# A change to a kernel

A Trainium2 kernel in raw Bass. Each change is traced through the code before it is run; then its result is given, and at the end why.

## The inputs

The reference program's inputs, by name, type and shape:

~~~text
x: float32 [32, 128, 128]
ctx_1024: float32 [32, 128, 128]
L0_xattn_Wq: float32 [128, 128]
L0_xattn_bq: float32 [128]
L0_xattn_Wk: float32 [128, 128]
L0_xattn_bk: float32 [128]
L0_xattn_Wv: float32 [128, 128]
L0_xattn_bv: float32 [128]
L0_xattn_Wo: float32 [128, 128]
L0_xattn_bo: float32 [128]
L0_ffn_Win: float32 [128, 64]
L0_ffn_bin_: float32 [64]
L0_ffn_W1: float32 [64, 16]
L0_ffn_b1: float32 [64, 16]
L0_ffn_W2: float32 [64, 16]
L0_ffn_b2: float32 [64]
L0_ffn_Wout: float32 [64, 128]
L0_ffn_bout: float32 [128]
L1_xattn_ln_gamma: float32 [128]
L1_xattn_ln_beta: float32 [128]
L1_xattn_w_q: float32 [128, 1024]
L1_xattn_w_kv: float32 [128, 2048]
L1_xattn_w_out: float32 [1024, 128]
L1_xattn_b_out: float32 [128]
L1_xattn_gate: float32 [1]
L1_ffn_Wg: float32 [128, 8]
L1_ffn_bg: float32 [8]
L1_ffn_W1: float32 [8, 128, 512]
L1_ffn_b1: float32 [8, 512]
L1_ffn_W2: float32 [8, 512, 128]
L1_ffn_b2: float32 [8, 128]
~~~

## The kernel

This version passes the check below. Parts that the changes do not touch are left out, as marked.

~~~python
from contextlib import ExitStack
import concourse.bass as bass
from concourse import mybir
F32 = mybir.dt.float32
F32R = mybir.dt.float32r
I32 = mybir.dt.int32
U32 = mybir.dt.uint32
ALU = mybir.AluOpType
ACT = mybir.ActivationFunctionType
AX_X = mybir.AxisListType.X
P = 128
B = 32
J = 4
G = B // J
N = J * P
TOPK = 32
BLANK = -3.0e38
M, INNER = 64, 16
HT = M * INNER // P
HEADS, DH = 16, 64
QUADS = HEADS // 4 * J
E, HID = 8, 512
HC = HID // P
LN_EPS = 1e-5
GATE_EPS = 1e-12
LEAD = 1
A_PH, B_PH, C_PH, D_PH = range(4)
class Own:
    def __init__(self, eng, sem):
        self.eng, self.sem, self.base, self.n, self.i, self.per = eng, sem, 0, 0, 0, 0
    def round(self, i, per):
        self.i, self.per, self.n = i, per, 0
    def end_round(self):
        assert self.n == self.per, f"{self.n} marks in a round, {self.per} said"
    def end_loop(self, rounds):
        self.base += rounds * self.per
        self.i, self.per, self.n = 0, 0, 0
    def did(self, ins):
        ins.then_inc(self.sem, 1)
        self.n += 1
        return self.n
    def after(self, k=None):
        k = self.n if k is None else k
        self.eng.wait_ge(self.sem, self.i * self.per + (self.base + k))
    def after_apart(self, gone_by):
        self.after()
        self.eng.sem_inc(gone_by, 1)
def build(nc, t, out):
    with ExitStack() as ctx:
        def sb(name, shape, dt=F32):
            return ctx.enter_context(nc.sbuf_tensor(name, shape, dt))
        def sem(name):
            return ctx.enter_context(nc.semaphore(name))
# ... lines 54 to 65 left out
        nwt = sb("nwt", [P, 5, J])
        hid = sb("hid", [P, 8, N])
# ... lines 68 to 111 left out
        vp = sb("vp", [P, 2, HEADS * P])
        qp = sb("qp", [P, HEADS, N // 2])
        pr = hid[:, 0:3, :]
        pt = hid[:, 3:5, :]
        nmax = sb("nmax", [P, 3, 4])
        psum_ = sb("psum_", [P, 3, 4])
        prec = sb("prec", [P, 3, 4])
        w1hi = sb("w1hi", [P, E * HID], F32R)
        w1lo = sb("w1lo", [P, E * HID], F32R)
        w2e = sb("w2e", [P, E * HC, P])
        wg = sb("wg", [P, E])
        bg = sb("bg", [P, E])
        b2e = sb("b2e", [E, P])
        iota = sb("iota", [P, E])
        iota_i = sb("iota_i", [P, E], I32)
        lg = sb("lg", [P, J, E])
        lmax = sb("lmax", [P, J])
        ge = sb("ge", [P, J, E])
        gs = sb("gs", [P, J])
        gr = sb("gr", [P, J])
        g8 = sb("g8", [P, J, 8])
        gi = sb("gi", [P, J, 8], U32)
        gif = sb("gif", [P, J, 8])
        gm = sb("gm", [P, 2, J, E])
        gw = sb("gw", [P, J, E])
        gT = ctx_raw[0:E, :]
        acc = c32
        vflat = vp[:, :, :].rearrange("p j n -> p (j n)")
        wq_raw = vflat[:, 0:1024]
        wkv_raw = vflat[:, 1024:3072]
        wo_raw = vflat[:, 3072:4096].rearrange("p (a n) -> p a n", n=P)
        w1_raw = vflat[:, 0:4096]
        qflat = qp[:, :, :].rearrange("p h n -> p (h n)")
        wT = [qflat[:, 1024 * k:1024 * (k + 1)].rearrange("p (a n) -> p a n", n=P) for k in range(3)]
        w1b = qflat[:, 3072:4096]
        eflat = w2e[:, :, :].rearrange("p a n -> p (a n)")
        wz32 = eflat[:, 0:1024]
        woutrep = eflat[:, 1024:2048].rearrange("p (k n) -> p k n", n=P)
        ps = ctx.enter_context(nc.psum_tensor("ps", [P, 8, N], F32))
        ld_w0 = sem("ld_w0")
        ld_rows = sem("ld_rows")
        ld_w = sem("ld_w")
        ld_e = sem("ld_e")
        ld_x = sem("ld_x")
        ld_ctx = sem("ld_ctx")
        ident_ok = sem("ident_ok")
        pool_own = sem("pool_own")
        dve_own = sem("dve_own")
        act_own = sem("act_own")
        gone_by = sem("gone_by")
# ... lines 162 to 164 left out
        xn_ok = sem("xn_ok")
        xn_turned = sem("xn_turned")
        x32_ok = sem("x32_ok")
        xsplit_ok = sem("xsplit_ok")
        ctx_turned = sem("ctx_turned")
        ctxA_ok = sem("ctxA_ok")
        x_done = [sem(f"x_done{p}") for p in range(3)]
        a_q, a_k, a_v, a_s, a_t, a_o = map(sem, ("a_q", "a_k", "a_v", "a_s", "a_t", "a_o"))
        a_qe, a_ke, a_ve, a_se, a_te = map(sem, ("a_qe", "a_ke", "a_ve", "a_se", "a_te"))
        a_first = sem("a_first")
        a_exp = sem("a_exp")
        a_p = sem("a_p")
        b_z, b_ra, b_rv, b_o = map(sem, ("b_z", "b_ra", "b_rv", "b_o"))
        c_fed, c_qe, c_ve, c_s, c_max = map(sem, ("c_fed", "c_qe", "c_ve", "c_s", "c_max"))
        c_exp, c_norm, c_t, c_te, c_pv = map(sem, ("c_exp", "c_norm", "c_t", "c_te", "c_pv"))
        c_csplit, c_c32 = sem("c_csplit"), sem("c_c32")
        d_lg, d_lgs, d_ex, d_gate, d_gt, d_gte, d_b2, d_init = map(
            sem, ("d_lg", "d_lgs", "d_ex", "d_gate", "d_gt", "d_gte", "d_b2", "d_init"))
        d_l1, d_g, d_l2, d_comb, d_store = map(sem, ("d_l1", "d_g", "d_l2", "d_comb", "d_store"))
        SIGNALS = {
            "pe": (xn_turned, ctx_turned, a_q, a_k, a_v, a_s, a_t, a_o, b_z, b_o, c_fed, c_s, c_t, c_pv, d_lg, d_gt, d_b2, d_l1, d_l2),
            "act": (x32_ok, ctxA_ok, a_qe, a_ke, a_ve, a_se, a_te, a_exp, b_ra, c_qe, c_exp, c_te, d_ex, d_g),
            "dve": (xn_ok, xsplit_ok, a_first, a_p, b_rv, c_ve, c_max, c_norm, c_csplit, d_lgs, d_gate, d_gte, d_init, d_comb, *x_done),
            "pool": (c_c32,),
        }
        def start(eng, who):
            for s in SIGNALS[who]:
                eng.sem_inc(s, LEAD)
        NW0, NROWS, NLW = 4, 23, 3
        def grp(a, i):
            return a[:, bass.ds(i, 1), :].rearrange("p a n -> p (a n)")
        def blk(a, j):
            return a[:, P * j:P * (j + 1)]
        def bank(b):
            return ps[:, b, :]
        def groups(eng, step):
            with eng.Fori(0, G - 1) as i:
                step(i, False)
            step(G - 1, True)
        FEEDS = []
# ... lines 205 to 208 left out
        NF = len(FEEDS)
        def q_before(f):
            return sum(kind == "q" for kind, _, _ in FEEDS[:f])
        def four_heads(w, s):
            return w[:, :].rearrange("p (g a o n) -> p g a o n", g=2, a=4, o=2)[:, s % 4 // 2, :, s % 2, :]
        TURN, CTURN = 7, 6
        block = ctx.enter_context(nc.Block())
        @block.sync
        def _(sp):
# ... lines 218 to 220 left out
            def row(a):
                return a.rearrange("(a n) -> a n", a=1)
# ... lines 223 to 249 left out
            wo4 = t["L0_ffn_Wout"].rearrange("(k q) n -> q k n", k=HT)
            for q in range(P // INNER):
                sp.dma_start(woutrep[INNER * q:INNER * (q + 1), :, :],
                             wo4[q:q + 1, :, :].to_broadcast([INNER, HT, P])).then_inc(ld_w, 16)
            sp.dma_start(wq_raw, t["L1_xattn_w_q"]).then_inc(ld_w, 16)
            sp.dma_start(wkv_raw, t["L1_xattn_w_kv"]).then_inc(ld_w, 16)
            sp.dma_start(wo_raw, t["L1_xattn_w_out"].rearrange("(a p) n -> p a n", p=P)).then_inc(ld_w, 16)
            sp.wait_ge(set_dve, 12)
            sp.dma_start(w1_raw.rearrange("p (e h) -> p e h", e=E), t["L1_ffn_W1"].rearrange("e p h -> p e h")).then_inc(ld_e, 16)
            sp.dma_start(w2e[:, :, :].rearrange("p (e c) n -> p e c n", e=E),
                         t["L1_ffn_W2"].rearrange("e (c p) n -> p e c n", p=P)).then_inc(ld_e, 16)
            out_v = out.rearrange("(g j) t d -> t g j d", j=J)
            with sp.Fori(0, G) as i:
                sp.wait_ge(d_comb, LEAD + E * i + E)
                sp.dma_start(out_v[:, bass.ds(i, 1), :, :].rearrange("t a j d -> t (a j) d"),
                             acc[:, :].rearrange("p (j d) -> p j d", j=J)).then_inc(d_store, 16)
            sp.wait_ge(d_store, 16 * LEAD + 16 * G)
        NROWS += 1
        NLW += P // INNER
        @block.gpsimd
        def _(pool):
# ... lines 271 to 291 left out
            with pool.Fori(0, G - 1) as i:
                for j in range(J):
                    pool.wait_ge(c_s, LEAD + QUADS * i + 4 * j + 4)
                    pool.tensor_copy(blk(c32, j), blk(grp(ctxT_all, i + 1), j)).then_inc(c_c32, 1)
        @block.tensor
        def _(pe):
            start(pe, "pe")
            def turn(dst, src, n=P, mark=None):
                ins = pe.transpose(dst, src, ident[0:n, 0:n])
                if mark is not None:
                    ins.then_inc(mark, 1)
            def split_mm(dst, wh, wl, ah, al, mark=None):
                pe.matmul(dst, wh, ah, start=True, stop=False)
                pe.matmul(dst, wh, al, start=False, stop=False)
                ins = pe.matmul(dst, wl, ah, start=False, stop=True)
                if mark is not None:
                    ins.then_inc(mark, 1)
            def turn_x(n):
                pe.wait_ge(xn_ok, LEAD + n + 1)
                pe.wait_ge(x32_ok, LEAD + n)
                for j in range(J):
                    turn(blk(bank(TURN), j), blk(xn, j), mark=xn_turned if j == J - 1 else None)
            def turn_ctx(i):
                pe.wait_ge(ld_ctx, 16 * i + 16)
                pe.wait_ge(ctxA_ok, LEAD + 2 * i)
                for j in range(J):
                    turn(blk(bank(CTURN), j), blk(ctx_raw, j), mark=ctx_turned if j == J - 1 else None)
# ... lines 319 to 394 left out
            def b_step(i, last):
                n = G * B_PH + i
                pe.wait_ge(xsplit_ok, LEAD + i + 1)
                for k in range(HT):
                    s, per = (b_ra, b_rv)[k % 2], HT // 2
                    pe.wait_ge(s, LEAD + per * i + (k // 2 - 1 if k >= 4 else 0))
                    w = slice(P * k, P * (k + 1))
                    split_mm(bank(k % 4), wzhi[:, w], wzlo[:, w], xhi[:, :], xlo[:, :], mark=b_z)
                pe.wait_ge(b_ra, LEAD + 4 * i + 4)
                pe.wait_ge(b_rv, LEAD + 4 * i + 4)
                pe.wait_ge(x_done[B_PH], LEAD + J * i)
                for j in range(J):
                    for k in range(HT):
                        ins = pe.matmul(blk(bank(4 + j // 2), j % 2), blk(hid[:, k, :], j), w2o[:, k, :],
                                        start=(k == 0), stop=(k == HT - 1))
                    if j % 2:
                        ins.then_inc(b_o, 1)
                    if j == 1:
                        turn_x(n + 1)
# ... lines 414 to 417 left out
            def c_step(i, last):
                n = G * C_PH + i
                def feed_bank(f):
                    if f < 2:
                        pe.wait_ge(c_ve, LEAD + QUADS * i)
                        pe.wait_ge(c_qe, LEAD + 16 * i)
                    else:
                        kind, s, a = FEEDS[f - 2]
                        if kind == "q":
                            pe.wait_ge(c_qe, LEAD + 16 * i + q_before(f - 2) + 1)
                        else:
                            pe.wait_ge(c_ve, LEAD + QUADS * i + s + 1)
                    return bank(4 + f % 2)
                def feed_q(f):
                    b = feed_bank(f)
                    _, s, a = FEEDS[f]
                    c = slice(0, N // 2) if s < 8 else slice(N // 2, N)
                    for k in range(2):
                        h = 4 * (s % 4) + 2 * a + k
                        w = slice(P * h, P * (h + 1))
                        split_mm(b[:, N // 2 * k:N // 2 * (k + 1)], mhi[:, w], mlo[:, w], xhi[:, c], xlo[:, c],
                                 mark=c_fed if k else None)
                def feed_v(f):
                    b = feed_bank(f)
                    _, s, _ = FEEDS[f]
                    j, q = s // 4, s % 4
                    if q == 0:
                        pe.wait_ge(c_csplit, LEAD + J * i + j + 1)
                    w = slice(N * q, N * (q + 1))
                    split_mm(b, blk(chi, j), blk(clo, j), vohi[:, w], volo[:, w], mark=c_fed)
                def scores(s):
                    j, q = s // 4, s % 4
                    if q == 0:
                        pe.wait_ge(c_c32, LEAD + J * i + j + 1)
                    if j % 2 == 0:
                        pe.wait_ge(c_qe, LEAD + 16 * i + 8 * (j // 2) + 2 * q + 2)
                    pe.wait_ge(c_exp, LEAD + QUADS * i + max(s - 2, 0))
                    for a in range(4):
                        ins = pe.matmul(blk(bank(s % 3), a), blk(qp[:, 4 * q + a, :], j % 2), blk(c32, j),
                                        start=True, stop=True)
                    ins.then_inc(c_s, 1)
                def turn_p(s):
                    pe.wait_ge(c_norm, LEAD + QUADS * i + s + 1)
                    pe.wait_ge(c_te, LEAD + QUADS * i + s)
                    for a in range(4):
                        turn(blk(bank(3), a), blk(pr[:, s % 3, :], a), mark=c_t if a == 3 else None)
                def attend(s):
                    j, q = s // 4, s % 4
                    pe.wait_ge(c_te, LEAD + QUADS * i + s + 1)
                    pe.wait_ge(c_ve, LEAD + QUADS * i + s + 1)
                    if q == 0:
                        pe.wait_ge(x_done[C_PH], LEAD + J * i + j)
                    for a in range(4):
                        h = 4 * q + a
                        ins = pe.matmul(bank(6)[:, 0:P], blk(pt[:, s % 2, :], a), blk(vp[:, j % 2, :], h),
                                        start=(h == 0), stop=(h == HEADS - 1))
                    ins.then_inc(c_pv, 1)
                pe.wait_ge(xsplit_ok, LEAD + G + i + 1)
                for s in range(QUADS + 3):
                    if s < QUADS:
# ... lines 478 to 485 left out
                    if s == (15 if last else 9):
                        turn_x(n + 1)
            pe.wait_ge(x_done[B_PH], LEAD + B)
            groups(pe, c_step)
            def d_step(i, last):
                n = G * D_PH + i
                def layer1(e):
                    for c in range(HC):
                        if e == 0:
                            pe.wait_ge(d_g, LEAD + E * HC * i)
                        else:
                            pe.wait_ge(d_g, LEAD + E * HC * i + HC * (e - 1) + c + 1)
                        w = slice(HID * e + P * c, HID * e + P * (c + 1))
                        split_mm(bank(c), w1hi[:, w], w1lo[:, w], xhi[:, :], xlo[:, :], mark=d_l1)
                def layer2(e):
                    pe.wait_ge(d_g, LEAD + E * HC * i + HC * (e + 1))
                    pe.wait_ge(d_comb, LEAD + E * i + max(e - 1, 0))
                    for j in range(J):
                        for c in range(HC):
                            ins = pe.matmul(blk(bank(4 + e % 2), j), blk(hid[:, HC * (e % 2) + c, :], j),
                                            w2e[:, HC * e + c, :], start=(c == 0), stop=(c == HC - 1))
                    ins.then_inc(d_l2, 1)
                pe.wait_ge(x32_ok, LEAD + n + 1)
                pe.wait_ge(d_init, LEAD + i)
                for j in range(J):
                    ins = pe.matmul(bank(6)[:, E * j:E * (j + 1)], blk(x32, j), wg[:, :], start=True, stop=True)
                ins.then_inc(d_lg, 1)
                pe.wait_ge(xsplit_ok, LEAD + 2 * G + i + 1)
                for s in range(E + 1):
                    if s < E:
                        layer1(s)
                    if s == 2:
                        pe.wait_ge(d_gate, LEAD + i + 1)
                        for j in range(J):
                            ins = pe.transpose(bank(6)[0:E, P * j:P * (j + 1)], gw[:, j, :], ident[:, :])
                        ins.then_inc(d_gt, 1)
                    if s >= 1:
                        layer2(s - 1)
                    if s == 2:
                        pe.wait_ge(d_gte, LEAD + i + 1)
                        for j in range(J):
                            ins = pe.matmul(blk(bank(6), j), gT[:, P * j:P * (j + 1)], b2e[:, :], start=True, stop=True)
                        ins.then_inc(d_b2, 1)
                    if s == 6 and not last:
                        turn_x(n + 1)
            pe.wait_ge(x_done[C_PH], LEAD + B)
            pe.wait_ge(c_te, LEAD + QUADS * G)
            groups(pe, d_step)
        @block.scalar
        def _(act):
            start(act, "act")
            def empty_turn(n, aff, *freed):
                act.wait_ge(xn_turned, LEAD + n + 1)
                for s, v in freed:
                    act.wait_ge(s, LEAD + v)
                if aff:
                    act.activation(x32[:, :], bank(TURN), ACT.Identity, scale=cols[:, VC + 2:VC + 3],
                                   bias=cols[:, VC + 3:VC + 4]).then_inc(x32_ok, 1)
                else:
                    act.activation(x32[:, :], bank(TURN), ACT.Copy).then_inc(x32_ok, 1)
            def empty_ctx(i):
                act.wait_ge(ctx_turned, LEAD + i + 1)
                act.wait_ge(a_v, LEAD + i)
                act.wait_ge(a_k, LEAD + i)
                act.activation(ctxA, bank(CTURN), ACT.Copy).then_inc(ctxA_ok, 1)
                act.activation(grp(ctxT_all, i), bank(CTURN), ACT.Copy).then_inc(ctxA_ok, 1)
            act.wait_ge(set_pe, 1)
            act.activation(w0T[:, :, :].rearrange("p a n -> p (a n)"), bank(0)[:, 0:3 * P], ACT.Copy).then_inc(set_act, 1)
            act.wait_ge(set_pe, 2)
            act.activation(cols[:, 0:B1C + 32], bank(1)[:, 0:B1C + 32], ACT.Copy).then_inc(set_act, 1)
            act.wait_ge(ld_rows, 16 * NROWS)
            act.activation(tgate[:, :], gate[:, :], ACT.Tanh).then_inc(act_own, 1)
            for s in range(6):
                act.wait_ge(set_pe, 4 + s)
                act.activation(wT[s // 2][:, 4 * (s % 2):4 * (s % 2) + 4, :].rearrange("p a n -> p (a n)"),
                               bank(3 + s % 3), ACT.Copy).then_inc(set_act, 1)
            act.wait_ge(act_own, 1)
            for s in range(8):
                act.wait_ge(set_pe, 10 + s)
                src = bank(3 + s % 3).rearrange("p (a n) -> p a n", n=P)
                if s < 4:
                    act.activation(four_heads(mhi, s), src, ACT.Copy, scale=-1.0 / 8).then_inc(act_own, 1)
                else:
                    act.activation(four_heads(vohi, s), src, ACT.Copy, scale=tgate[:, 0:1]).then_inc(act_own, 1)
            act.wait_ge(set_pe, 3)
            act.activation(wvo[:, :], blk(bank(2), 0), ACT.Copy).then_inc(set_act, 1)
            def a_front(i):
                act.wait_ge(a_q, LEAD + i + 1)
                act.wait_ge(a_s, LEAD + i)
                act.activation(qA, bank(0), ACT.Identity, bias=cols[:, VC:VC + 1]).then_inc(a_qe, 1)
                act.wait_ge(a_k, LEAD + i + 1)
                act.activation(kA, bank(1), ACT.Identity, bias=cols[:, VC + 1:VC + 2]).then_inc(a_ke, 1)
            def scores_out(i):
                act.wait_ge(a_s, LEAD + i + 1)
                act.activation(sA, bank(3), ACT.Copy, scale=P ** -0.5).then_inc(a_se, 1)
            def values_out(i):
                act.wait_ge(a_v, LEAD + i + 1)
                act.wait_ge(a_o, LEAD + i)
                act.activation(vA, bank(2), ACT.Copy).then_inc(a_ve, 1)
            def a_step(i, last):
                if last:
                    empty_turn(i + 1, False, (a_q, i + 1))
                else:
                    empty_turn(i + 1, False, (a_q, i + 1))
                    empty_ctx(i + 1)
                    a_front(i + 1)
                act.wait_ge(a_first, LEAD + i + 1)
                act.wait_ge(a_se, LEAD + i + 1)
                act.wait_ge(a_t, LEAD + i)
# ... lines 595 to 601 left out
                act.wait_ge(a_o, LEAD + i)
                act.activation(ptA, bank(4), ACT.Copy).then_inc(a_te, 1)
                if not last:
                    values_out(i + 1)
            empty_turn(0, False)
            empty_ctx(0)
            a_front(0)
            scores_out(0)
            values_out(0)
            groups(act, a_step)
            act.wait_ge(ld_e, 32)
            act.activation(w1hi[:, :], w1_raw, ACT.Copy).then_inc(act_own, 1)
            def b_step(i, last):
                n = G * B_PH + i
                act.wait_ge(b_o, LEAD + 2 * i)
                for k in range(0, HT, 2):
                    act.wait_ge(b_z, LEAD + HT * i + k + 1)
                    act.activation(hid[:, k, :], bank(k % 4), ACT.Relu, bias=cols[:, CC + k:CC + k + 1]).then_inc(b_ra, 1)
                empty_turn(n + 1, last, (b_z, HT * i + HT))
            groups(act, b_step)
            def c_step(i, last):
                n = G * C_PH + i
                for s in range(QUADS + 3):
                    for f, (kind, fs, a) in enumerate(FEEDS):
                        if fs == s and kind == "q":
                            h = 4 * (s % 4) + 2 * a
                            act.wait_ge(c_fed, LEAD + NF * i + f + 1)
                            act.activation(qp[:, h:h + 2, :].rearrange("p h n -> p (h n)"), bank(4 + f % 2),
                                           ACT.Copy).then_inc(c_qe, 1)
                    if s < QUADS:
                        r = s % 3
                        act.wait_ge(c_max, LEAD + QUADS * i + s + 1)
                        if s >= 3:
                            act.wait_ge(c_t, LEAD + QUADS * i + s - 2)
# ... lines 636 to 639 left out
                    if 2 <= s < QUADS + 2:
                        act.wait_ge(c_t, LEAD + QUADS * i + s - 1)
                        if s >= 4:
                            act.wait_ge(c_pv, LEAD + QUADS * i + s - 3)
                        act.activation(pt[:, s % 2, :], bank(3), ACT.Copy).then_inc(c_te, 1)
                    if s == (15 if last else 12):
                        empty_turn(n + 1, not last, (c_fed, NF * i + 27))
            groups(act, c_step)
            def d_step(i, last):
                n = G * D_PH + i
                act.wait_ge(d_lgs, LEAD + i + 1)
                act.activation(ge[:, :, :], lg[:, :, :], ACT.Exp).then_inc(d_ex, 1)
                for e in range(E):
                    if e >= 2:
                        act.wait_ge(d_l2, LEAD + E * i + e - 1)
                    else:
                        act.wait_ge(d_l2, LEAD + E * i)
                    for c in range(HC):
                        act.wait_ge(d_l1, LEAD + E * HC * i + HC * e + c + 1)
                        act.activation(hid[:, HC * (e % 2) + c, :], bank(c), ACT.Gelu,
                                       bias=cols[:, B1C + HC * e + c:B1C + HC * e + c + 1]).then_inc(d_g, 1)
                if not last:
                    empty_turn(n + 1, False, (d_l1, E * HC * i + E * HC))
            groups(act, d_step)
        @block.vector
        def _(dve):
            start(dve, "dve")
            own = Own(dve, dve_own)
            def rstd(into):
                own.after()
                own.did(dve.tensor_scalar(nwt[:, 0, :].bitcast(I32), var[:, :].bitcast(I32), 1, None,
                                          ALU.arith_shift_right))
                own.after()
                own.did(dve.tensor_scalar(nwt[:, 1, :].bitcast(I32), nwt[:, 0, :].bitcast(I32), -1.0,
                                          float(0x5F3759DF), ALU.mult, ALU.add))
                y = 1
                for k in range(4):
                    z = into if k == 3 else nwt[:, 4 if y == 1 else 1, :]
                    own.after()
                    own.did(dve.tensor_tensor(nwt[:, 2, :], nwt[:, y, :], nwt[:, y, :], ALU.mult))
                    own.after()
                    own.did(dve.scalar_tensor_tensor(nwt[:, 3, :], nwt[:, 2, :], -0.5, var[:, :], ALU.mult, ALU.mult))
                    own.after()
                    own.did(dve.scalar_tensor_tensor(z, nwt[:, 3, :], 1.5, nwt[:, y, :], ALU.add, ALU.mult))
                    y = 4 if y == 1 else 1
            def norm(src, dst, mark=None):
                for j in range(J):
                    own.did(dve.bn_stats(stats[:, j, :], blk(src, j)))
# ... lines 688 to 692 left out
                rstd(nwt[:, 0, :])
                own.after()
                for j in range(J):
                    ins = dve.tensor_scalar(blk(dst, j), blk(src, j), mv[:, j, 0:1], nwt[:, 0, j:j + 1],
                                            ALU.subtract, ALU.mult)
                    if mark is None or j < J - 1:
                        own.did(ins)
                    else:
                        ins.then_inc(mark, 1)
            NORM = 8 + 1 + 2 + 12 + 3
            def norm_x(n, src, twice):
                dve.wait_ge(xn_turned, LEAD + n)
                if twice:
                    norm(src, xn1)
                    own.after()
                    norm(xn1, xn, xn_ok)
                else:
                    norm(src, xn, xn_ok)
            def split_x(n):
                dve.wait_ge(x32_ok, LEAD + n + 1)
                own.did(dve.tensor_copy(xhi[:, :], x32[:, :]))
                own.after()
                dve.tensor_tensor(xlo[:, :], x32[:, :], xhi[:, :].bitcast(F32), ALU.subtract).then_inc(xsplit_ok, 1)
            def update(src, i, j, bias, done):
                own.did(dve.tensor_tensor(rowsum[:, :], src, bias[:, :], ALU.add))
                own.after()
                xj = blk(grp(x_all, i), j)
                dve.tensor_tensor(xj, xj, rowsum[:, :], ALU.add).then_inc(done, 1)
            dve.wait_ge(ld_rows, 16 * NROWS)
            hb = crow[:, :].rearrange("k (q h) -> k q h", h=INNER)
            own.did(dve.tensor_tensor(hb, w1row[:, :].rearrange("k (q h) -> k q h", h=INNER),
                                      binrow[:, 0:M // HT].unsqueeze(2).to_broadcast([HT, M // HT, INNER]), ALU.mult))
            own.after()
            dve.tensor_tensor(crow[:, :], crow[:, :], b1row[:, :], ALU.add).then_inc(set_dve, 1)
            own.did(dve.tensor_tensor(wz32.rearrange("p (m h) -> p m h", h=INNER),
                                      w1b.rearrange("p (m h) -> p m h", h=INNER),
# ... lines 729 to 734 left out
            own.after()
            dve.tensor_tensor(wzlo[:, :], wz32, wzhi[:, :].bitcast(F32), ALU.subtract).then_inc(set_dve, 1)
            dve.wait_ge(ld_w, 16 * NLW)
            for k in range(HT):
                ins = dve.tensor_scalar(w2o[:, k, :], woutrep[:, k, :], cols[:, W2C + k:W2C + k + 1], None, ALU.mult)
            ins.then_inc(set_dve, 1)
            for s in range(8):
                dve.wait_ge(act_own, 2 + s)
                src = bank(3 + s % 3).rearrange("p (a n) -> p a n", n=P)
                if s < 4:
                    dve.scalar_tensor_tensor(four_heads(mlo, s), src, -1.0 / 8, four_heads(mhi, s).bitcast(F32),
                                             ALU.mult, ALU.subtract).then_inc(set_dve, 1)
                else:
                    dve.scalar_tensor_tensor(four_heads(volo, s), src, tgate[:, 0:1], four_heads(vohi, s).bitcast(F32),
                                             ALU.mult, ALU.subtract).then_inc(set_dve, 1)
            dve.wait_ge(set_act, 9)
            own.did(dve.tensor_tensor(boA[:, :], blk(bank(2), 1), bo_in[:, 0, :], ALU.add))
# ... lines 752 to 757 left out
            def a_step(i, last):
# ... lines 759 to 766 left out
                for r in range(TOPK // 8):
# ... lines 768 to 774 left out
                    for j in range(J):
                        ins = dve.match_replace(blk(work, j), top8[:, r, j, :], blk(sA if r == 0 else work, j), BLANK)
                        if r == 0 and j == J - 1:
                            ins.then_inc(a_first, 1)
                            dve.wait_ge(a_first, LEAD + i + 1)
                        else:
                            own.did(ins)
                    own.after_apart(gone_by)
                dve.wait_ge(a_exp, LEAD + i + 1)
                for j in range(J):
                    ins = dve.scalar_tensor_tensor(blk(eA, j), blk(work, j), BLANK, blk(eA, j), ALU.is_equal, ALU.mult,
                                                   accum_out=sumA[:, j:j + 1])
                    ins.then_inc(a_p, 1)
                dve.wait_ge(a_p, LEAD + J * i + J)
                own.did(dve.reciprocal(rA[:, :], sumA[:, :]))
                dve.wait_ge(a_o, LEAD + i + 1)
                own.after()
                for j in range(J):
# ... lines 793 to 795 left out
                    xj = blk(grp(x_all, i), j)
                    dve.tensor_tensor(xj, xj, rowsum[:, :], ALU.add).then_inc(x_done[A_PH], 1)
                    dve.wait_ge(x_done[A_PH], LEAD + J * i + j + 1)
                if last:
                    split_x(i + 1)
            def run(step, per, extra=0):
                with dve.Fori(0, G - 1) as i:
                    own.round(i, per)
                    step(i, False)
                    own.end_round()
                own.end_loop(G - 1)
                own.round(0, per + extra)
                step(G - 1, True)
                own.end_round()
                own.end_loop(1)
            run(a_step, NORM + 1 + 32 - 1 + 1 + J + 32 - 32, 1)
            def b_step(i, last):
                n = G * B_PH + i
                dve.wait_ge(b_o, LEAD + 2 * i)
                for k in range(1, HT, 2):
                    dve.wait_ge(b_z, LEAD + HT * i + k + 1)
                    dve.tensor_scalar(hid[:, k, :], bank(k % 4), cols[:, CC + k:CC + k + 1], 0.0,
                                      ALU.add, ALU.max).then_inc(b_rv, 1)
                if last:
                    dve.wait_ge(x_done[B_PH], LEAD + J)
                    norm_x(n + 1, x_all[:, 0, :], True)
                else:
                    norm_x(n + 1, grp(x_all, i + 1), False)
                for half in range(2):
                    dve.wait_ge(b_o, LEAD + 2 * i + half + 1)
                    for j in range(2 * half, 2 * half + 2):
                        update(blk(bank(4 + half), j % 2), i, j, boB, x_done[B_PH])
                        dve.wait_ge(x_done[B_PH], LEAD + J * i + j + 1)
                    if half == 0:
                        split_x(n + 1)
            dve.wait_ge(act_own, 10)
            own.did(dve.tensor_tensor(w1lo[:, :], w1_raw, w1hi[:, :].bitcast(F32), ALU.subtract))
            own.base += own.n
            own.n = 0
            dve.wait_ge(x_done[A_PH], LEAD + B)
            run(b_step, NORM + J + 1, NORM + 1)
            def split_ctx(src, j):
                own.did(dve.tensor_copy(blk(chi, j), src))
                own.after()
                dve.tensor_tensor(blk(clo, j), src, blk(chi, j).bitcast(F32), ALU.subtract).then_inc(c_csplit, 1)
            def c_step(i, last):
                n = G * C_PH + i
                for s in range(QUADS + 4):
                    if s >= 7 and (s - 7) % 4 == 0:
                        j = (s - 7) // 4
                        dve.wait_ge(c_pv, LEAD + QUADS * i + 4 * j + 4)
                        update(bank(6)[:, 0:P], i, j, boC, x_done[C_PH])
                        dve.wait_ge(x_done[C_PH], LEAD + J * i + j + 1)
                    if s < QUADS:
                        f = FEEDS.index(("v", s, 0))
                        dve.wait_ge(c_fed, LEAD + NF * i + f + 1)
                        dve.tensor_copy(vp[:, s // 4 % 2, N * (s % 4):N * (s % 4 + 1)], bank(4 + f % 2)).then_inc(c_ve, 1)
                        dve.wait_ge(c_s, LEAD + QUADS * i + s + 1)
                        dve.tensor_reduce(nmax[:, s % 3, :], bank(s % 3).rearrange("p (a n) -> p a n", n=P),
                                          AX_X, ALU.min).then_inc(c_max, 1)
                    if 1 <= s < QUADS + 1:
                        r = (s - 1) % 3
# ... lines 858 to 861 left out
                        dve.tensor_tensor(pv, pv, prec[:, r, :].unsqueeze(2).to_broadcast([P, 4, P]),
                                          ALU.mult).then_inc(c_norm, 1)
                    if s == 6:
                        if last:
                            dve.wait_ge(x_done[C_PH], LEAD + 1)
                        else:
                            norm_x(n + 1, grp(x_all, i + 1), True)
                    if s == 13 and last:
                        dve.wait_ge(x_done[C_PH], LEAD + J * i)
                        norm_x(n + 1, x_all[:, 0, :], False)
                    if s == (16 if last else 13):
                        split_x(n + 1)
                    if s >= 5 and (s - 5) % 4 == 0 and not last:
                        j = (s - 5) // 4
                        if j < J:
                            split_ctx(blk(grp(ctxT_all, i + 1), j), j)
            dve.wait_ge(x_done[B_PH], LEAD + B)
            for j in range(J):
                split_ctx(ctxT_all[:, 0, P * j:P * (j + 1)], j)
            own.base += J
            own.n = 0
            run(c_step, QUADS + 2 * NORM + 1 + 1 + J + J, -NORM - 1 - J)
            def d_step(i, last):
                n = G * D_PH + i
                bcast = lambda a: a.unsqueeze(2).to_broadcast([P, J, E])
                dve.wait_ge(d_lg, LEAD + i + 1)
                own.did(dve.tensor_tensor(lg[:, :, :], bank(6)[:, 0:J * E].rearrange("p (j e) -> p j e", e=E),
                                          bg[:, :].unsqueeze(1).to_broadcast([P, J, E]), ALU.add))
                own.after()
                own.did(dve.tensor_reduce(lmax[:, :], lg[:, :, :], AX_X, ALU.max))
                own.after()
                dve.tensor_tensor(lg[:, :, :], lg[:, :, :], bcast(lmax[:, :]), ALU.subtract).then_inc(d_lgs, 1)
                dve.wait_ge(d_ex, LEAD + i + 1)
                own.did(dve.tensor_reduce(gs[:, :], ge[:, :, :], AX_X, ALU.add))
                own.after()
                own.did(dve.reciprocal(gr[:, :], gs[:, :]))
                own.after()
                own.did(dve.tensor_tensor(lg[:, :, :], ge[:, :, :], bcast(gr[:, :]), ALU.mult))
                own.after_apart(gone_by)
                for j in range(J):
                    own.did(dve.max(g8[:, j, :], lg[:, j, :]))
                own.after_apart(gone_by)
                for j in range(J):
                    own.did(dve.max_index(gi[:, j, :], g8[:, j, :], lg[:, j, :]))
                own.after()
                own.did(dve.tensor_copy(gif[:, :, :], gi[:, :, :]))
                own.after()
                for k in range(2):
                    own.did(dve.tensor_tensor(gm[:, k, :, :], iota[:, :].unsqueeze(1).to_broadcast([P, J, E]),
                                              bcast(gif[:, :, k]), ALU.is_equal))
                own.after()
                own.did(dve.tensor_tensor(gm[:, 0, :, :], gm[:, 0, :, :], gm[:, 1, :, :], ALU.add))
                own.after()
                own.did(dve.tensor_tensor(ge[:, :, :], lg[:, :, :], gm[:, 0, :, :], ALU.mult))
                own.after()
                own.did(dve.tensor_reduce(gs[:, :], ge[:, :, :], AX_X, ALU.add))
                own.after()
                own.did(dve.tensor_scalar(gs[:, :], gs[:, :], GATE_EPS, None, ALU.max))
                own.after()
                own.did(dve.reciprocal(gr[:, :], gs[:, :]))
                own.after()
                dve.wait_ge(d_gt, LEAD + i)
                dve.tensor_tensor(gw[:, :, :], ge[:, :, :], bcast(gr[:, :]), ALU.mult).then_inc(d_gate, 1)
                dve.wait_ge(d_gt, LEAD + i + 1)
                dve.wait_ge(d_b2, LEAD + i)
                dve.tensor_copy(gT[:, :], bank(6)[0:E, :]).then_inc(d_gte, 1)
                dve.wait_ge(d_b2, LEAD + i + 1)
                dve.wait_ge(d_store, 16 * LEAD + 16 * i)
                dve.tensor_tensor(acc[:, :], grp(x_all, i), bank(6), ALU.add).then_inc(d_init, 1)
                dve.wait_ge(d_init, LEAD + i + 1)
                for e in range(E):
                    dve.wait_ge(d_l2, LEAD + E * i + e + 1)
                    for j in range(J):
                        ins = dve.scalar_tensor_tensor(blk(acc, j), blk(bank(4 + e % 2), j), gw[:, j, e:e + 1],
                                                       blk(acc, j), ALU.mult, ALU.add)
                    ins.then_inc(d_comb, 1)
                    dve.wait_ge(d_comb, LEAD + E * i + e + 1)
                    if e == 3 and not last:
                        norm_x(n + 1, grp(x_all, i + 1), False)
                    if e == 6 and not last:
                        split_x(n + 1)
            dve.wait_ge(x_done[C_PH], LEAD + B)
            GATES = 2 + 3 + 2 * J + 1 + 2 + 1 + 1 + 1 + 1 + 1
            run(d_step, GATES + NORM + 1, -NORM - 1)
_INS = ['x', 'ctx_1024', 'L0_xattn_Wq', 'L0_xattn_bq', 'L0_xattn_Wk', 'L0_xattn_bk', 'L0_xattn_Wv', 'L0_xattn_bv',
        'L0_xattn_Wo', 'L0_xattn_bo', 'L0_ffn_Win', 'L0_ffn_bin_', 'L0_ffn_W1', 'L0_ffn_b1', 'L0_ffn_W2',
        'L0_ffn_b2', 'L0_ffn_Wout', 'L0_ffn_bout', 'L1_xattn_ln_gamma', 'L1_xattn_ln_beta', 'L1_xattn_w_q',
        'L1_xattn_w_kv', 'L1_xattn_w_out', 'L1_xattn_b_out', 'L1_xattn_gate', 'L1_ffn_Wg', 'L1_ffn_bg',
        'L1_ffn_W1', 'L1_ffn_b1', 'L1_ffn_W2', 'L1_ffn_b2']
def kernel(**inputs):
    import numpy as np
    import concourse.bacc as bacc
# ... lines 954 to 956 left out
    for name in _INS:
        a = np.ascontiguousarray(inputs[name])
        arrays[f"in_{name}"] = a
        t[name] = nc.dram_tensor(f"in_{name}", a.shape, mybir.dt.from_np(a.dtype), kind="ExternalInput").ap()
    out = nc.dram_tensor("out_0", (B, P, P), F32, kind="ExternalOutput").ap()
# ... lines 962 to 965 left out
~~~

## The check

Each version is built for the chip and then run in the instruction-level simulator with its race detector on. The run must end, and the outputs must be finite and agree with the reference within bounds. A version can fail by a data race, a semaphore race, a deadlock, NaN or inf, wrong values, a read of memory that it has not written, or a refusal by the build. The simulator fills memory that was never written with NaN and refuses most reads of bytes that still belong to an earlier tile.

## Change 1, to the kernel above

~~~diff
--- before.py
+++ after.py
@@ -3,6 +3,7 @@
 from concourse import mybir
 F32 = mybir.dt.float32
 F32R = mybir.dt.float32r
+F16 = mybir.dt.float16
 I32 = mybir.dt.int32
 U32 = mybir.dt.uint32
 ALU = mybir.AluOpType
@@ -118,7 +119,10 @@
         prec = sb("prec", [P, 3, 4])
         w1hi = sb("w1hi", [P, E * HID], F32R)
         w1lo = sb("w1lo", [P, E * HID], F32R)
-        w2e = sb("w2e", [P, E * HC, P])
+        w2hi = sb("w2hi", [P, E * HC, P], F16)
+        w2lo = sb("w2lo", [P, E * HC, P], F16)
+        h16 = vp[:, :, :].rearrange("p j n -> p (j n)").bitcast(F16).rearrange("p (a k n) -> p a k n", a=2, n=N)
+        hhi, hlo = h16[:, 0, :, :], h16[:, 1, :, :]
         wg = sb("wg", [P, E])
         bg = sb("bg", [P, E])
         b2e = sb("b2e", [E, P])
@@ -144,9 +148,9 @@
         qflat = qp[:, :, :].rearrange("p h n -> p (h n)")
         wT = [qflat[:, 1024 * k:1024 * (k + 1)].rearrange("p (a n) -> p a n", n=P) for k in range(3)]
         w1b = qflat[:, 3072:4096]
-        eflat = w2e[:, :, :].rearrange("p a n -> p (a n)")
-        wz32 = eflat[:, 0:1024]
-        woutrep = eflat[:, 1024:2048].rearrange("p (k n) -> p k n", n=P)
+        w2_raw = qflat[:, 0:4096]
+        wz32 = w2hi[:, :, :].rearrange("p a n -> p (a n)").bitcast(F32)[:, 0:1024]
+        woutrep = w2lo[:, :, :].rearrange("p a n -> p (a n)").bitcast(F32)[:, 0:1024].rearrange("p (k n) -> p k n", n=P)
         ps = ctx.enter_context(nc.psum_tensor("ps", [P, 8, N], F32))
         ld_w0 = sem("ld_w0")
         ld_rows = sem("ld_rows")
@@ -180,11 +184,12 @@
         c_csplit, c_c32 = sem("c_csplit"), sem("c_c32")
         d_lg, d_lgs, d_ex, d_gate, d_gt, d_gte, d_b2, d_init = map(
             sem, ("d_lg", "d_lgs", "d_ex", "d_gate", "d_gt", "d_gte", "d_b2", "d_init"))
+        d_h = sem("d_h")
         d_l1, d_g, d_l2, d_comb, d_store = map(sem, ("d_l1", "d_g", "d_l2", "d_comb", "d_store"))
         SIGNALS = {
             "pe": (xn_turned, ctx_turned, a_q, a_k, a_v, a_s, a_t, a_o, b_z, b_o, c_fed, c_s, c_t, c_pv, d_lg, d_gt, d_b2, d_l1, d_l2),
             "act": (x32_ok, ctxA_ok, a_qe, a_ke, a_ve, a_se, a_te, a_exp, b_ra, c_qe, c_exp, c_te, d_ex, d_g),
-            "dve": (xn_ok, xsplit_ok, a_first, a_p, b_rv, c_ve, c_max, c_norm, c_csplit, d_lgs, d_gate, d_gte, d_init, d_comb, *x_done),
+            "dve": (xn_ok, xsplit_ok, a_first, a_p, b_rv, c_ve, c_max, c_norm, c_csplit, d_lgs, d_gate, d_gte, d_init, d_comb, d_h, *x_done),
             "pool": (c_c32,),
         }
         def start(eng, who):
@@ -256,7 +261,7 @@
             sp.dma_start(wo_raw, t["L1_xattn_w_out"].rearrange("(a p) n -> p a n", p=P)).then_inc(ld_w, 16)
             sp.wait_ge(set_dve, 12)
             sp.dma_start(w1_raw.rearrange("p (e h) -> p e h", e=E), t["L1_ffn_W1"].rearrange("e p h -> p e h")).then_inc(ld_e, 16)
-            sp.dma_start(w2e[:, :, :].rearrange("p (e c) n -> p e c n", e=E),
+            sp.dma_start(w2_raw.rearrange("p (e c n) -> p e c n", e=E, c=HC),
                          t["L1_ffn_W2"].rearrange("e (c p) n -> p e c n", p=P)).then_inc(ld_e, 16)
             out_v = out.rearrange("(g j) t d -> t g j d", j=J)
             with sp.Fori(0, G) as i:
@@ -498,12 +503,15 @@
                         w = slice(HID * e + P * c, HID * e + P * (c + 1))
                         split_mm(bank(c), w1hi[:, w], w1lo[:, w], xhi[:, :], xlo[:, :], mark=d_l1)
                 def layer2(e):
-                    pe.wait_ge(d_g, LEAD + E * HC * i + HC * (e + 1))
+                    pe.wait_ge(d_h, LEAD + E * i + e + 1)
                     pe.wait_ge(d_comb, LEAD + E * i + max(e - 1, 0))
                     for j in range(J):
                         for c in range(HC):
-                            ins = pe.matmul(blk(bank(4 + e % 2), j), blk(hid[:, HC * (e % 2) + c, :], j),
-                                            w2e[:, HC * e + c, :], start=(c == 0), stop=(c == HC - 1))
+                            k, w = HC * (e % 2) + c, HC * e + c
+                            dst = blk(bank(4 + e % 2), j)
+                            pe.matmul(dst, blk(hhi[:, k, :], j), w2hi[:, w, :], start=(c == 0), stop=False)
+                            pe.matmul(dst, blk(hhi[:, k, :], j), w2lo[:, w, :], start=False, stop=False)
+                            ins = pe.matmul(dst, blk(hlo[:, k, :], j), w2hi[:, w, :], start=False, stop=(c == HC - 1))
                     ins.then_inc(d_l2, 1)
                 pe.wait_ge(x32_ok, LEAD + n + 1)
                 pe.wait_ge(d_init, LEAD + i)
@@ -519,13 +527,13 @@
                         for j in range(J):
                             ins = pe.transpose(bank(6)[0:E, P * j:P * (j + 1)], gw[:, j, :], ident[:, :])
                         ins.then_inc(d_gt, 1)
-                    if s >= 1:
-                        layer2(s - 1)
                     if s == 2:
                         pe.wait_ge(d_gte, LEAD + i + 1)
                         for j in range(J):
                             ins = pe.matmul(blk(bank(6), j), gT[:, P * j:P * (j + 1)], b2e[:, :], start=True, stop=True)
                         ins.then_inc(d_b2, 1)
+                    if s >= 1:
+                        layer2(s - 1)
                     if s == 6 and not last:
                         turn_x(n + 1)
             pe.wait_ge(x_done[C_PH], LEAD + B)
@@ -611,6 +619,7 @@
             groups(act, a_step)
             act.wait_ge(ld_e, 32)
             act.activation(w1hi[:, :], w1_raw, ACT.Copy).then_inc(act_own, 1)
+            act.activation(w2hi[:, :, :].rearrange("p a n -> p (a n)"), w2_raw, ACT.Copy).then_inc(act_own, 1)
             def b_step(i, last):
                 n = G * B_PH + i
                 act.wait_ge(b_o, LEAD + 2 * i)
@@ -650,10 +659,7 @@
                 act.wait_ge(d_lgs, LEAD + i + 1)
                 act.activation(ge[:, :, :], lg[:, :, :], ACT.Exp).then_inc(d_ex, 1)
                 for e in range(E):
-                    if e >= 2:
-                        act.wait_ge(d_l2, LEAD + E * i + e - 1)
-                    else:
-                        act.wait_ge(d_l2, LEAD + E * i)
+                    act.wait_ge(d_h, LEAD + E * i + max(e - 1, 0))
                     for c in range(HC):
                         act.wait_ge(d_l1, LEAD + E * HC * i + HC * e + c + 1)
                         act.activation(hid[:, HC * (e % 2) + c, :], bank(c), ACT.Gelu,
@@ -673,8 +679,8 @@
                 own.did(dve.tensor_scalar(nwt[:, 1, :].bitcast(I32), nwt[:, 0, :].bitcast(I32), -1.0,
                                           float(0x5F3759DF), ALU.mult, ALU.add))
                 y = 1
-                for k in range(4):
-                    z = into if k == 3 else nwt[:, 4 if y == 1 else 1, :]
+                for k in range(3):
+                    z = into if k == 2 else nwt[:, 4 if y == 1 else 1, :]
                     own.after()
                     own.did(dve.tensor_tensor(nwt[:, 2, :], nwt[:, y, :], nwt[:, y, :], ALU.mult))
                     own.after()
@@ -699,7 +705,7 @@
                         own.did(ins)
                     else:
                         ins.then_inc(mark, 1)
-            NORM = 8 + 1 + 2 + 12 + 3
+            NORM = 8 + 1 + 2 + 9 + 3
             def norm_x(n, src, twice):
                 dve.wait_ge(xn_turned, LEAD + n)
                 if twice:
@@ -830,6 +836,9 @@
                         split_x(n + 1)
             dve.wait_ge(act_own, 10)
             own.did(dve.tensor_tensor(w1lo[:, :], w1_raw, w1hi[:, :].bitcast(F32), ALU.subtract))
+            dve.wait_ge(act_own, 11)
+            own.did(dve.tensor_tensor(w2lo[:, :, :].rearrange("p a n -> p (a n)"), w2_raw,
+                                      w2hi[:, :, :].rearrange("p a n -> p (a n)"), ALU.subtract))
             own.base += own.n
             own.n = 0
             dve.wait_ge(x_done[A_PH], LEAD + B)
@@ -881,47 +890,14 @@
             own.base += J
             own.n = 0
             run(c_step, QUADS + 2 * NORM + 1 + 1 + J + J, -NORM - 1 - J)
-            def d_step(i, last):
-                n = G * D_PH + i
-                bcast = lambda a: a.unsqueeze(2).to_broadcast([P, J, E])
-                dve.wait_ge(d_lg, LEAD + i + 1)
-                own.did(dve.tensor_tensor(lg[:, :, :], bank(6)[:, 0:J * E].rearrange("p (j e) -> p j e", e=E),
-                                          bg[:, :].unsqueeze(1).to_broadcast([P, J, E]), ALU.add))
-                own.after()
-                own.did(dve.tensor_reduce(lmax[:, :], lg[:, :, :], AX_X, ALU.max))
-                own.after()
-                dve.tensor_tensor(lg[:, :, :], lg[:, :, :], bcast(lmax[:, :]), ALU.subtract).then_inc(d_lgs, 1)
-                dve.wait_ge(d_ex, LEAD + i + 1)
-                own.did(dve.tensor_reduce(gs[:, :], ge[:, :, :], AX_X, ALU.add))
-                own.after()
-                own.did(dve.reciprocal(gr[:, :], gs[:, :]))
-                own.after()
-                own.did(dve.tensor_tensor(lg[:, :, :], ge[:, :, :], bcast(gr[:, :]), ALU.mult))
-                own.after_apart(gone_by)
-                for j in range(J):
-                    own.did(dve.max(g8[:, j, :], lg[:, j, :]))
-                own.after_apart(gone_by)
-                for j in range(J):
-                    own.did(dve.max_index(gi[:, j, :], g8[:, j, :], lg[:, j, :]))
-                own.after()
-                own.did(dve.tensor_copy(gif[:, :, :], gi[:, :, :]))
-                own.after()
-                for k in range(2):
-                    own.did(dve.tensor_tensor(gm[:, k, :, :], iota[:, :].unsqueeze(1).to_broadcast([P, J, E]),
-                                              bcast(gif[:, :, k]), ALU.is_equal))
-                own.after()
-                own.did(dve.tensor_tensor(gm[:, 0, :, :], gm[:, 0, :, :], gm[:, 1, :, :], ALU.add))
-                own.after()
-                own.did(dve.tensor_tensor(ge[:, :, :], lg[:, :, :], gm[:, 0, :, :], ALU.mult))
-                own.after()
-                own.did(dve.tensor_reduce(gs[:, :], ge[:, :, :], AX_X, ALU.add))
-                own.after()
-                own.did(dve.tensor_scalar(gs[:, :], gs[:, :], GATE_EPS, None, ALU.max))
-                own.after()
-                own.did(dve.reciprocal(gr[:, :], gs[:, :]))
-                own.after()
-                dve.wait_ge(d_gt, LEAD + i)
-                dve.tensor_tensor(gw[:, :, :], ge[:, :, :], bcast(gr[:, :]), ALU.mult).then_inc(d_gate, 1)
+            def split_h(i, e):
+                k = slice(HC * (e % 2), HC * (e % 2 + 1))
+                dve.wait_ge(d_g, LEAD + E * HC * i + HC * (e + 1))
+                dve.wait_ge(d_l2, LEAD + E * i + max(e - 1, 0))
+                own.did(dve.tensor_copy(hhi[:, k, :], hid[:, k, :]))
+                own.after()
+                dve.tensor_tensor(hlo[:, k, :], hid[:, k, :], hhi[:, k, :], ALU.subtract).then_inc(d_h, 1)
+            def acc_init(i):
                 dve.wait_ge(d_gt, LEAD + i + 1)
                 dve.wait_ge(d_b2, LEAD + i)
                 dve.tensor_copy(gT[:, :], bank(6)[0:E, :]).then_inc(d_gte, 1)
@@ -929,7 +905,55 @@
                 dve.wait_ge(d_store, 16 * LEAD + 16 * i)
                 dve.tensor_tensor(acc[:, :], grp(x_all, i), bank(6), ALU.add).then_inc(d_init, 1)
                 dve.wait_ge(d_init, LEAD + i + 1)
-                for e in range(E):
+            def d_step(i, last):
+                n = G * D_PH + i
+                bcast = lambda a: a.unsqueeze(2).to_broadcast([P, J, E])
+                dve.wait_ge(d_lg, LEAD + i + 1)
+                own.did(dve.tensor_tensor(lg[:, :, :], bank(6)[:, 0:J * E].rearrange("p (j e) -> p j e", e=E),
+                                          bg[:, :].unsqueeze(1).to_broadcast([P, J, E]), ALU.add))
+                own.after()
+                own.did(dve.tensor_reduce(lmax[:, :], lg[:, :, :], AX_X, ALU.max))
+                own.after()
+                dve.tensor_tensor(lg[:, :, :], lg[:, :, :], bcast(lmax[:, :]), ALU.subtract).then_inc(d_lgs, 1)
+                dve.wait_ge(d_ex, LEAD + i + 1)
+                own.did(dve.tensor_reduce(gs[:, :], ge[:, :, :], AX_X, ALU.add))
+                own.after()
+                own.did(dve.reciprocal(gr[:, :], gs[:, :]))
+                own.after()
+                own.did(dve.tensor_tensor(lg[:, :, :], ge[:, :, :], bcast(gr[:, :]), ALU.mult))
+                own.after_apart(gone_by)
+                for j in range(J):
+                    own.did(dve.max(g8[:, j, :], lg[:, j, :]))
+                own.after_apart(gone_by)
+                for j in range(J):
+                    own.did(dve.max_index(gi[:, j, :], g8[:, j, :], lg[:, j, :]))
+                own.after()
+                own.did(dve.tensor_copy(gif[:, :, :], gi[:, :, :]))
+                own.after()
+                for k in range(2):
+                    own.did(dve.tensor_tensor(gm[:, k, :, :], iota[:, :].unsqueeze(1).to_broadcast([P, J, E]),
+                                              bcast(gif[:, :, k]), ALU.is_equal))
+                own.after()
+                own.did(dve.tensor_tensor(gm[:, 0, :, :], gm[:, 0, :, :], gm[:, 1, :, :], ALU.add))
+                own.after()
+                own.did(dve.tensor_tensor(ge[:, :, :], lg[:, :, :], gm[:, 0, :, :], ALU.mult))
+                own.after()
+                own.did(dve.tensor_reduce(gs[:, :], ge[:, :, :], AX_X, ALU.add))
+                own.after()
+                own.did(dve.tensor_scalar(gs[:, :], gs[:, :], GATE_EPS, None, ALU.max))
+                own.after()
+                own.did(dve.reciprocal(gr[:, :], gs[:, :]))
+                own.after()
+                dve.wait_ge(d_gt, LEAD + i)
+                dve.tensor_tensor(gw[:, :, :], ge[:, :, :], bcast(gr[:, :]), ALU.mult).then_inc(d_gate, 1)
+                for e in range(E + 1):
+                    if e < E:
+                        split_h(i, e)
+                    if e == 0:
+                        continue
+                    if e == 1:
+                        acc_init(i)
+                    e -= 1
                     dve.wait_ge(d_l2, LEAD + E * i + e + 1)
                     for j in range(J):
                         ins = dve.scalar_tensor_tensor(blk(acc, j), blk(bank(4 + e % 2), j), gw[:, j, e:e + 1],
@@ -941,7 +965,7 @@
                     if e == 6 and not last:
                         split_x(n + 1)
             dve.wait_ge(x_done[C_PH], LEAD + B)
-            GATES = 2 + 3 + 2 * J + 1 + 2 + 1 + 1 + 1 + 1 + 1
+            GATES = E + 2 + 3 + 2 * J + 1 + 2 + 1 + 1 + 1 + 1 + 1
             run(d_step, GATES + NORM + 1, -NORM - 1)
 _INS = ['x', 'ctx_1024', 'L0_xattn_Wq', 'L0_xattn_bq', 'L0_xattn_Wk', 'L0_xattn_bk', 'L0_xattn_Wv', 'L0_xattn_bv',
         'L0_xattn_Wo', 'L0_xattn_bo', 'L0_ffn_Win', 'L0_ffn_bin_', 'L0_ffn_W1', 'L0_ffn_b1', 'L0_ffn_W2',
~~~

### Trace

1. The hunks in order.
 - F16 is named.
 - `w2e` becomes `w2hi`, `w2lo` (F16); `h16` views `vp` as F16, split into `hhi`, `hlo`.
 - `w2_raw` views `qp`; `wz32` moves onto `w2hi`, `woutrep` onto `w2lo`.
 - Semaphore `d_h` is added, in the "dve" list.
 - The W2 DMA targets `w2_raw`.
 - PE `layer2` waits `d_h` and issues three F16 matmuls per chunk; in `d_step` the `d_b2` block moves ahead of `layer2` at s=2.
 - ACT writes `w2hi`; its gelu waits `d_h` instead of `d_l2`.
 - `rstd` runs three Newton steps, and NORM carries 9 for 12.
 - DVE writes `w2lo`.
 - `split_h` and `acc_init` appear, the expert loop is skewed by one, and GATES gains E.

2. Shapes. `vp` holds 2*2048 fp32 = 16 KiB per partition = 8192 halves; (a=2, k=8, n=512) is 8192. `w2hi` holds 4096 halves = 2048 fp32, and `wz32` takes 1024 of them; `woutrep` likewise fits in `w2lo`. `qp` is 16*256 = 4096 fp32, exactly `w2_raw`. SBUF use is unchanged: 16 KiB leaves, 8+8 arrive.

3. Does the W2 DMA overwrite `wT` or `w1b` while they are needed? It follows `sp.wait_ge(set_dve, 12)`. The printed DVE marks are crow, wzlo, w2o and eight splits: 11, so the twelfth is in a left-out line. Each split s waits `act_own` 2+s, and ACT issued that after `set_pe` 10+s, so all eight weight products, the evident readers of `wT`, are done. The printed reader of `w1b` is the `wz32` multiply, followed by `own.after()` and the marked `wzlo`. At most one of the twelve marks is hidden, so 12 cannot be met without nearly the whole chain, its final splits included.

4. Does phase A use `qp` under another name? `qA`, `kA`, `ptA` are named in lines before `qp` exists, and every alias after it is printed: `wT`, `w1b`, `w2_raw`. So `w2_raw` survives until ACT and DVE read it.

5. `w2hi` overwrites `wz32`, `w2lo` overwrites `woutrep`. ACT waits `ld_e` 32, whose DMAs were issued after `set_dve` 12, hence after `wzlo` and `w2o`. `act_own` counts tanh 1, eight products 9, w1hi 10, w2hi 11; DVE waits 11 before `w2lo`. Both are written before any `layer2`.

6. `qp` is next written by ACT in phase C after `c_fed`. PE reaches C after `x_done[B_PH]` = LEAD+B. `own.base += own.n` carries both setup subtractions, so the first `own.after()` in B waits for `w2lo` to finish reading `w2_raw` before any `x_done[B_PH]` mark.

7. `hhi`/`hlo` over `vp`. The last readers are `attend` matmuls. DVE has `dve.wait_ge(x_done[C_PH], LEAD + B)` before `run(d_step, ...)`, and each such update waited `c_pv`. PE matmuls complete in program order per the Trainium skill's TensorE page, so no attend read remains.

8. Gelu slot reuse, with `d_l2` removed from ACT. PE no longer reads `hid` in D; DVE `split_h` does. For e=2 ACT waits `d_h` LEAD+8i+1, meaning `split_h(0)` finished; e=7 waits +6, meaning `split_h(5)`, the same half. For e=0, i>0 it waits 8i, all earlier splits. The `tensor_copy` read is finished too, because `own.after()` stands between it and the marked subtract. At i=0 the wait is met by LEAD, and the old `pr`/`pt` readers are covered since `d_l1` follows PE's waits on `x_done[C_PH]` and `c_te`.

9. `hhi` reuse. `split_h(e)` waits `d_l2` 8i+max(e-1,0): e=2 needs `layer2(0)`, e=7 needs `layer2(5)`, and e=0 of a later round needs all 8i. PE reads after `d_h` 8i+e+1, which also implies the removed `d_g` wait. Banks 4/5 keep `d_comb`: e=2 needs combine 0.

10. Deadlock question, i=0. PE: layer1(0), layer1(1), layer2(0), which needs `split_h(0)`; DVE issues that right after `gw`. DVE then runs `split_h(1)`, needing gelu(1), which needs only layer1(1). PE at s=2: layer1(2), gate transposes, then waits `d_gte`. DVE in `acc_init` supplies it after `d_gt`, then waits `d_b2`. Had `layer2(1)` stayed ahead it would only have needed `split_h(1)`. After b2, layer2(1) runs and DVE combines expert 0. No cycle.

11. Middle and end. At e=4 of the skewed loop DVE does split_h(4) (layer1(4) at s=4), combine 3, then `norm_x`; PE's `turn_x` at s=6 waits `xn_ok` only after layer2(5), which needs split_h(5), issued after the norm without needing anything beyond layer1(5). At e=7: split_h(7) needs gelu(7), gelu(7) needs split_h(5) and layer1(7). Combine 6, then `split_x`, needs `empty_turn`, which needs all `d_l1` and the turn at s=6. At e=8 only combine 7 remains. The rebinding `e -= 1` is harmless in a Python range loop.

12. Counts. Each `split_h` calls `own.did` once: 8 per round = E in GATES; its subtract marks `d_h`. The remaining gate marks total 2+3+8+1+2+5, as the constant says. `rstd` now marks 2+9, matching 2+9 in NORM. Newton: y goes 1, 4, 1; the last step reads slots 3 and 1 and writes slot 0, no stale slot. Bit-trick error about 3e-2 falls to 2e-3, 5e-6, then below fp32 rounding.

13. DVE read-after-write: the combine reads `gw` and `acc`. `gw` completion is implied by `d_gt` i+1, since PE waited `d_gate`; `acc` by the `d_init` wait in `acc_init`. Both still stand before combine 0.

14. Operands. Both matmul operands are F16 and the output is fp32 in PSUM; `start` is on the first of 12 matmuls per j, groups are sequential, so no open group loses its bits. DVE computes in fp32 internally, so fp32 minus F16 into F16 is an ordinary converted elementwise operation in SBUF. The Trainium skill does not say how the simulator handles F16 subnormals.

15. Values: hi plus lo carries about 22 bits, and the dropped lo*lo term is near 2^-22. Small `w2lo` residuals may be subnormal, with absolute error around 3e-8. Even flushed, the loss is at most about 6e-5 per weight, averaged over a contraction of 512. Routing uses fp32 `wg` and `x32`, untouched.

16. Weighing. No step reached a fault. The riskiest new access is DVE overwriting `hhi`/`hlo` while PE may still read them, closed by `dve.wait_ge(d_l2, LEAD + E * i + max(e - 1, 0))`; next comes the W2 DMA onto `qp`, closed by `sp.wait_ge(set_dve, 12)`. Residual doubt lies in width-changing bitcasts and the error bound. The version is expected to pass.

Verdict before the run: it passes the check (chance of passing: 86 in 100).

### Result

The version passed the check.

## Why change 1 passed

A near version deadlocked:

~~~text
DeadlockException: Deadlock detected!
simulate(): machine quiescent with 5 timeline(s) still parked — deadlock:
  Core 0: DVE waits for PE, PE waits for DVE.
  The program has branches, so an instruction said to be still to come may never run.
  Core 0: DVE is stuck at I-5745 (FusedRegOps, just before kernel.py:906): d_b2 (Sem159) is 1 and must be >= 2. PE I-1836 (Matmult, kernel.py:535) would add 1, but comes 52 instructions after I-1783, where PE is stuck; 1 more instruction would add to it.
[cut]
~~~

From that version to this one:

~~~diff
--- before.py
+++ after.py
@@ -528,6 +528,4 @@
                             ins = pe.transpose(bank(6)[0:E, P * j:P * (j + 1)], gw[:, j, :], ident[:, :])
                         ins.then_inc(d_gt, 1)
-                    if s >= 1:
-                        layer2(s - 1)
                     if s == 2:
                         pe.wait_ge(d_gte, LEAD + i + 1)
@@ -535,4 +533,6 @@
                             ins = pe.matmul(blk(bank(6), j), gT[:, P * j:P * (j + 1)], b2e[:, :], start=True, stop=True)
                         ins.then_inc(d_b2, 1)
+                    if s >= 1:
+                        layer2(s - 1)
                     if s == 6 and not last:
                         turn_x(n + 1)
@@ -951,6 +951,7 @@
                         split_h(i, e)
                     if e == 0:
+                        continue
+                    if e == 1:
                         acc_init(i)
-                        continue
                     e -= 1
                     dve.wait_ge(d_l2, LEAD + E * i + e + 1)
~~~

The change could most easily have broken in the first round, because `layer2` now waits on DVE's `d_h` instead of ACT's `d_g`. In the near version DVE ran `acc_init` straight after `split_h(i, 0)`, then `continue`. PE placed `layer2(s - 1)` between the gate transposes and the bias matmuls.

At s=2, i=0, `layer2(1)` needs `d_h` LEAD+2 = 3, hence `split_h(i, 1)`. DVE stood before it in `acc_init`, at `dve.wait_ge(d_b2, LEAD + i + 1)`. The message shows this wait: `d_b2` is 1 and must be 2, with PE's adding matmul still behind its stuck instruction. The part of the message shown says that PE waits for DVE but names no semaphore for it; it is likely `d_h`. `layer2(1)` has 4*4*3 = 48 matmuls, which fits the 52 instructions.

This version runs `acc_init` under `if e == 1:`, after `split_h(i, 1)`, and issues the `d_b2` matmuls before `layer2`. By the code either move alone breaks this cycle; neither alone was run. In the kernel before change 1 the old PE order was safe because `layer2(1)` waited only for ACT's `d_g` and for `d_comb` at LEAD.

The deciding rule comes from the code, and the message bears it out: each engine here issues in program order, so a wait must not stand ahead of the work its partner needs before it can meet that wait.

On a chip. No chip run of this version is shown, and a pass in the simulator leaves that open.

The trace in hindsight. The forecast was right. Step 10 decided it, by following DVE's `acc_init` and PE's s=2 order to "No cycle".

Step 11 is false where split_h(5) is "issued after the norm without needing anything beyond layer1(5)". It also waits `d_l2` LEAD+8i+4, which is `layer2(3)`, and gelu(5), which waits `d_h` LEAD+8i+4, which is `split_h(3)`. Both precede it, so no cycle follows.

Step 3's "At most one of the twelve marks is hidden" rested on left-out lines: 11 are printed, so at least one is hidden, and no printed line bounds the rest. Step 4 likewise trusted that left-out lines hold no later alias.

The pass settles, for the simulator, the bitcasts and the error bound of step 16.

To carry over. When a wait moves from one engine's semaphore to another's, check in the first round that the new producer is not itself blocked, earlier in its program order, on work the waiter issues later.
